# Modulated normalisation, attention across two batches, then SiLU-gated feed-forward block

A Trainium2 kernel in raw Bass, and a series of changes to it. Each change is traced through the code, then its result is given.

A first phase streams four pairs of token chunks through layer-norm statistics, computes the modulation vectors by matmul, and reduces two-by-two attention scores to per-channel coefficients. The main phase then runs eight chunks of 38 weight slots each: gate/up slots 0 to 10, down slots 11 to 18, gate/up slots 19 to 28, a tail slot 29, and down slots 30 to 37. For each slot the sync engine loads `w_raw`, the scalar engine rounds it into `w_hi`, the vector engine writes the remainder into `w_lo`, and the tensor engine multiplies from a ring of two buffers. Meanwhile the pool engine prepares the next chunk's residual in `x2_next` and its normalised input in `h_next`, with its statistics summed by two extra matmuls. Semaphore counts, offset by chunk and loop index, order every engine against the others and against itself.

## The inputs

The reference program's inputs, by name, type and shape:

~~~text
L0_attn_x: float32 [2, 2048, 1024]
L0_ffn_W_gate: float32 [2752, 1024]
L0_ffn_W_up: float32 [2752, 1024]
L0_ffn_W_down: float32 [1024, 2752]
L0_c: float32 [2, 1024]
L0_wmod: float32 [1024, 6144]
~~~

## The kernel

This version passes the check below.

~~~python
import numpy as np
import concourse.bass as bass
from concourse import mybir
from concourse.alu_op_type import AluOpType as ALU
F32 = mybir.dt.float32
F32R = mybir.dt.float32r
ACT = mybir.ActivationFunctionType
P = 128
NB = 2
D = 1024
C = 2048
F = 2752
KD = D // P
CC = 256
T = NB * CC
NCH = C // CC
NPAIR = NCH // 2
NMOD = 6
FT = F // P
TAIL = F - FT * P
assert 2 * TAIL == P
HALF0 = (FT + 1) // 2
HALF1 = FT - HALF0
HT = HALF0
assert HALF1 + 1 == HT
GU = 2 * KD * P
GUT = KD * P
DN = HT * P
NGU = FT + 1
NDN = 2 * KD
NSLOT = NGU + NDN
P_DN0 = HALF0
P_GU1 = P_DN0 + KD
P_TAIL = P_GU1 + HALF1
P_DN1 = P_TAIL + 1
assert NSLOT == P_DN1 + KD and NSLOT % 2 == 0 and NGU % 2 == 0
WPART = 512
NPART = NMOD * D // WPART
LPP = WPART // P
SQ_RING = 4
EPS = 1e-5
GATE_MIN = 0.25
SCORE_SCALE = float(np.float32(1.0) / np.sqrt(np.float32(C)))
def build(nc, x, wgu, wgut, wdn, cT, wmod, out):
    base = (nc.sbuf_base + 63) // 64 * 64
    K = 1024
    def sb(name, shape, dt, at):
        return nc.alloc_sbuf_tensor_at(name, [P] + shape, dt, offset=base + at)
    xbuf = [sb("xbuf0", [2, KD, NB, CC], F32, 76 * K), sb("xbuf1", [2, KD, NB, CC], F32, 0)]
    dbuf = sb("dbuf", [2, KD, NB, CC], F32, 32 * K)
    x2_next = sb("x2_next", [KD, NB, CC], F32, 0)
    h_next = sb("h_next", [KD, NB, CC], F32, 16 * K)
    h_hi = sb("h_hi", [HT, T], F32R, 32 * K)
    h_lo = sb("h_lo", [HT, T], F32R, 54 * K)
    xn_hi = sb("xn_hi", [KD, T], F32R, 76 * K)
    xn_lo = sb("xn_lo", [KD, T], F32R, 92 * K)
    acc = sb("acc", [KD, NB, CC], F32, 108 * K)
    wm = [sb(f"wm{r}", [KD, WPART], F32, (124 + 16 * r) * K)  for r in range(2)]
    w_hi = [sb(f"w_hi{r}", [GU], F32R, (124 + 8 * r) * K) for r in range(2)]
    w_lo = [sb(f"w_lo{r}", [GU], F32R, (140 + 8 * r) * K) for r in range(2)]
    w_raw = [sb(f"w_raw{r}", [GU], F32, (156 + 8 * r) * K) for r in range(2)]
    sq = sb("sq", [SQ_RING, T], F32, 172 * K)
    sg = [sb(f"sg{r}", [T], F32, (172 + 2 * r) * K) for r in range(2)]
    prod = sb("prod", [T], F32, 176 * K)
    at = [180 * K]
    def small(name, shape, dt=F32):
        size = int(np.prod(shape)) * 4
        t = sb(name, shape, dt, at[0])
        at[0] += (size + 31) // 32 * 32
        return t
    presum = small("presum", [2, T])
    std = small("std", [2, T])
    rstd = small("rstd", [2, T])
    mean_row = small("mean_row", [2, T])
    junk_a = small("junk_a", [2, 2, CC])
    junk_v = small("junk_v", [2, 2, CC])
    ones = small("ones", [P])
    ct = small("ct", [KD, NB])
    silu_c = small("silu_c", [KD, NB])
    eps_t = small("eps_t", [1])
    part = [small(f"part{u}", [5, KD]) for u in range(2)]
    xs = small("xs", [5, KD])
    mod = small("mod", [NMOD, NB, KD])
    ca1 = small("ca1", [NB, KD])
    cb1 = small("cb1", [NB, KD])
    gate_a = small("gate_a", [2, NB, KD])
    gate_t = small("gate_t", [2, NB, KD])
    score = small("score", [NB, NB, KD])
    prob = small("prob", [NB, NB, KD])
    tmp = [small(f"tmp{i}", [NB, KD]) for i in range(5)]
    att = small("att", [NB, NB, KD])
    coef = small("coef", [3, NB, KD])
    pool_u, pool_v = presum[:, 0, :], presum[:, 1, :]
    pool_acc = mean_row[:, 0, :]
    pool_sq = mean_row[:, 1, :]
    stat1 = junk_a[:].rearrange("p r h c -> p r (h c)")
    mean2 = std[:, 1, :]
    std2 = std[:, 0, :]
    rstd2 = rstd[:, 0, :]
    assert base + at[0] <= nc.sbuf_usable_end, (base + at[0], nc.sbuf_usable_end)
    ps = nc.alloc_psum_tensor("ps", [P, 8, T], F32)
    ps_mean, ps_var, ps_mod = [ps[:, 0, :], ps[:, 1, :]], [ps[:, 2, :], ps[:, 3, :]], ps[:, 4, :]
    ps_gate, ps_up, ps_y = [ps[:, 0, :], ps[:, 1, :]], [ps[:, 2, :], ps[:, 3, :]], [ps[:, 4, :], ps[:, 5, :]]
    ps_mean2, ps_var2 = ps[:, 6, :], ps[:, 7, :]
    stats_dram = nc.dram_tensor("stats", [NCH, 2, T], F32, kind="Internal").ap()
    sem = nc.alloc_semaphore
    c_loaded, eps_ready, ones_ready = sem("c_loaded"), sem("eps_ready"), sem("ones_ready")
    x_loaded = [[sem(f"x_loaded{u}{h}") for h in range(2)] for u in range(2)]
    presum_ready, mean_mm, mean_row_ready = sem("presum_ready"), sem("mean_mm"), sem("mean_row_ready")
    centred, sq_ready, sq_used = sem("centred"), sem("sq_ready"), sem("sq_used")
    std_ready, rstd_ready, stats_saved = sem("std_ready"), sem("rstd_ready"), sem("stats_saved")
    xhat_ready, sqsum_done, cross_done = sem("xhat_ready"), sem("sqsum_done"), sem("cross_done")
    wm_loaded = [sem(f"wm_loaded{r}") for r in range(2)]
    silu_ready, mod_done = sem("silu_ready"), sem("mod_done")
    zeroed = sem("zeroed")
    shifted, exp_done, coef_ready = sem("shifted"), sem("exp_done"), sem("coef_ready")
    u0_ready, x20_ready, d20_ready, h20_ready = sem("u0_ready"), sem("x20_ready"), sem("d20_ready"), sem("h20_ready")
    dve_chain, pool_chain, pool_passed = sem("dve_chain"), sem("pool_chain"), sem("pool_passed")
    raw_loaded = [sem(f"raw_loaded{r}") for r in range(2)]
    hi_ready, lo_ready, slot_done = sem("hi_ready"), sem("lo_ready"), sem("slot_done")
    gu_bank_free, y_bank_free = sem("gu_bank_free"), sem("y_bank_free")
    silu_done, h_hi_done, h_ready = sem("silu_done"), sem("h_hi_done"), sem("h_ready")
    xn_hi_ready, xn_ready = sem("xn_hi_ready"), sem("xn_ready")
    next_free, next_x, next_stat = sem("next_free"), sem("next_x"), sem("next_stat")
    acc_ready, out_stored = sem("acc_ready"), sem("out_stored")
    sum2_ready, sq2_ready, stat2_mm, mean20_mm = sem("sum2_ready"), sem("sq2_ready"), sem("stat2_mm"), sem("mean20_mm")
    mean2_ready, std2_ready, rstd2_ready, h_next_ready = (
        sem("mean2_ready"), sem("std2_ready"), sem("rstd2_ready"), sem("h_next_ready"))
    def bc(ap, n):
        return ap[:, None, :].broadcast_to([P, n, T])
    def tok(ap):
        return ap.rearrange("p k b c -> p k (b c)")
    def kind_of(p):
        if p < P_DN0:
            return "gu", p, GU
        if p < P_GU1:
            return "dn", p - P_DN0, DN
        if p < P_TAIL:
            return "gu", p - KD, GU
        if p == P_TAIL:
            return "tail", FT, GUT
        return "dn", p - P_DN1 + KD, DN
    STEPS = []
    for first, end in ((0, P_DN0), (P_DN0, P_GU1), (P_GU1, P_TAIL), (P_TAIL, P_DN1), (P_DN1, P_DN1 + 1), (P_DN1 + 1, NSLOT)):
        n = max(0, (end - first - 2) // 2)
        if n:
            STEPS.append((first, n, 2))
        STEPS += [(p, 1, 1) for p in range(first + 2 * n, end)]
    def steps(eng, one):
        for first, n, per in STEPS:
            if n > 1:
                with eng.Fori(0, n) as i:
                    for u in range(per):
                        one(first + u, 2 * i)
            else:
                one(first, 0)
    block = nc.Block()
    with block as block:
        @block.sync
        def _(sp):
            def load_part(w):
                if w >= 2:
                    sp.wait_ge(mod_done, w - 1)
                sp.dma_start(wm[w % 2][:], wmod[w]).then_inc(wm_loaded[w % 2], 16)
            def load_pair(a):
                if a >= 2:
                    sp.wait_ge(centred, 2 * (a - 1))
                chunk = 2 * ((a + 1) % NPAIR)
                for h in range(2):
                    sp.dma_start(tok(xbuf[a % 2][:, h]), x[chunk + h].rearrange("p (k t) -> p k t", k=KD)).then_inc(
                        x_loaded[a % 2][h], 16)
            def save_stats(a):
                chunk = 2 * ((a + 1) % NPAIR)
                sp.wait_ge(mean_row_ready, 2 * (a + 1))
                sp.dma_start(stats_dram[chunk:chunk + 2, 0, :].rearrange("(o h) t -> o h t", o=1),
                             mean_row[0:1, :, :]).then_inc(stats_saved, 16)
                sp.wait_ge(rstd_ready, 2 * (a + 1))
                sp.dma_start(stats_dram[chunk:chunk + 2, 1, :].rearrange("(o h) t -> o h t", o=1),
                             rstd[0:1, :, :]).then_inc(stats_saved, 16)
            sp.dma_start(ct[:], cT).then_inc(c_loaded, 16)
            load_pair(0)
            load_part(0)
            load_part(1)
            load_pair(1)
            per_pair = NPART // NPAIR
            for a in range(NPAIR):
                for w in range(2 + per_pair * a, min(NPART, 2 + per_pair * (a + 1))):
                    load_part(w)
                save_stats(a)
                if a + 2 < NPAIR:
                    load_pair(a + 2)
            def load_slot(p, ahead, e):
                kind, n, size = kind_of(p % NSLOT)
                r = p % 2
                if not (isinstance(e, int) and e == 0 and isinstance(ahead, int) and p < 2):
                    sp.wait_ge(lo_ready, e * NSLOT + ahead + (p - 1))
                if kind == "gu":
                    src = wgu[bass.ds(ahead + n, 1), :, :]
                elif kind == "tail":
                    src = wgut[0:1, :, :]
                else:
                    src = wdn[bass.ds(ahead + n, 1), :, :]
                sp.dma_start(w_raw[r][:, 0:size], src.rearrange("o p w -> (o p) w")).then_inc(raw_loaded[r], 16)
            load_slot(0, 0, 0)
            load_slot(1, 0, 0)
            def store(p, ahead, e):
                m = p - P_DN1
                sp.wait_ge(y_bank_free, e * NDN + ahead + (2 + KD + m + 1))
                sp.dma_start(out[bass.ds(e, 1), :, bass.ds((ahead + m) * T, T)].rearrange("o p t -> (o p) t"),
                             acc[:, bass.ds(ahead + m, 1), :, :].rearrange("p o b c -> p (o b c)")).then_inc(out_stored, 16)
            def chunk(e, last):
                def one(p, ahead):
                    if not (last and p + 2 >= NSLOT):
                        load_slot(p + 2, ahead, e)
                    if p > P_DN1:
                        store(p - 1, ahead, e)
                    if p == P_DN0 - 3 and not last:
                        sp.wait_ge(next_free, e + 1)
                        sp.dma_start(x2_next[:].rearrange("p k b c -> p (k b c)"),
                                     x[bass.ds(e + 1, 1), :, :].rearrange("o p w -> (o p) w")).then_inc(next_x, 16)
                        sp.dma_start(stat1.rearrange("p s t -> p (s t)"),
                                     stats_dram[bass.ds(e + 1, 1), :, :].rearrange("o s t -> o (s t)").broadcast_to(
                                         [P, 2 * T])).then_inc(next_stat, 16)
                steps(sp, one)
                store(NSLOT - 1, 0, e)
            sp.wait_ge(stats_saved, 32 * NPAIR)
            with sp.Fori(0, NCH - 1) as e:
                chunk(e, False)
            chunk(NCH - 1, True)
            sp.wait_ge(out_stored, 16 * KD * NCH)
        @block.gpsimd
        def _(pool):
            g = nc.gpsimd
            g.memset(ones[:], 1.0).then_inc(ones_ready, 1)
            per_half = KD - 1
            with pool.Fori(0, NPAIR // 2) as t:
                for u in range(2):
                    for h in range(2):
                        done = t * (4 * (per_half - 1)) + (2 * u + h) * (per_half - 1)
                        pool.wait_ge(x_loaded[u][h], t * 16 + 16)
                        pool.wait_ge(mean_mm, t * 4 + 2 * u)
                        xk = tok(xbuf[u][:, h])
                        for k in range(1, KD):
                            ins = g.tensor_tensor(presum[:, h, :], xk[:, 0, :] if k == 1 else presum[:, h, :], xk[:, k, :],
                                                  ALU.add)
                            if k < KD - 1:
                                ins.then_inc(pool_chain, 1)
                                pool.wait_ge(pool_chain, done + k)
                            else:
                                ins.then_inc(presum_ready, 1)
            chain0 = NPAIR * 2 * (per_half - 1)
            def chunk(e, first):
                count = [0]
                total = chunk_links
                def pause(sem_, value):
                    pool.wait_ge(sem_, value)
                    pool.sem_inc(pool_passed, 1)
                def link(ins):
                    ins.then_inc(pool_chain, 1)
                    count[0] += 1
                    pause(pool_chain, e * total + (chain0 + count[0]))
                if not first:
                    pause(out_stored, e * (16 * KD))
                    for k in range(KD):
                        ins = g.tensor_copy(tok(acc)[:, k, :], tok(x2_next)[:, k, :])
                        if k < KD - 1:
                            ins.then_inc(acc_ready, 1)
                    link(ins)
                    pool.nop().then_inc(acc_ready, 1)
                    pool.nop().then_inc(next_free, 1)
                pool.wait_ge(next_x, e * 16 + 16)
                pool.wait_ge(next_stat, e * 16 + 16)
                pool.wait_ge(xn_ready, e + 1)
                hk, xk = tok(h_next), tok(x2_next)
                for k in range(KD):
                    link(g.tensor_tensor(hk[:, k, :], xk[:, k, :], stat1[:, 0, :], ALU.subtract))
                    link(g.tensor_tensor(hk[:, k, :], hk[:, k, :], stat1[:, 1, :], ALU.mult))
                    for n in range(NB):
                        cols = slice(n * CC, (n + 1) * CC)
                        g.tensor_scalar(pool_u[:, cols], h_next[:, k, n, :], coef[:, 0, n, k:k + 1],
                                        coef[:, 2, n, k:k + 1], ALU.mult, ALU.add)
                        ins = g.tensor_scalar(pool_v[:, cols], h_next[:, k, 1 - n, :], coef[:, 1, n, k:k + 1], 0.0,
                                              ALU.mult, ALU.add)
                    link(ins)
                    link(g.tensor_tensor(pool_u, pool_u, pool_v, ALU.add))
                    link(g.tensor_tensor(xk[:, k, :], xk[:, k, :], pool_u, ALU.add))
                    if k == 0:
                        if not first:
                            pause(stat2_mm, e * 2)
                        link(g.tensor_copy(pool_acc, xk[:, 0, :]))
                    elif k < KD - 1:
                        link(g.tensor_tensor(pool_acc, pool_acc, xk[:, k, :], ALU.add))
                    else:
                        g.tensor_tensor(pool_acc, pool_acc, xk[:, k, :], ALU.add).then_inc(sum2_ready, 1)
                pool.wait_ge(mean2_ready, e + 1)
                for k in range(KD):
                    link(g.tensor_tensor(hk[:, k, :], xk[:, k, :], mean2, ALU.subtract))
                    if k == 0:
                        link(g.tensor_tensor(pool_acc, hk[:, 0, :], hk[:, 0, :], ALU.mult))
                    else:
                        link(g.tensor_tensor(pool_sq, hk[:, k, :], hk[:, k, :], ALU.mult))
                        ins = g.tensor_tensor(pool_acc, pool_acc, pool_sq, ALU.add)
                        if k < KD - 1:
                            link(ins)
                        else:
                            ins.then_inc(sq2_ready, 1)
                pool.wait_ge(rstd2_ready, e + 1)
                for k in range(KD):
                    link(g.tensor_tensor(hk[:, k, :], hk[:, k, :], rstd2, ALU.mult))
                    for n in range(NB):
                        ins = g.tensor_scalar(h_next[:, k, n, :], h_next[:, k, n, :], cb1[:, n, k:k + 1],
                                              mod[:, 3, n, k:k + 1], ALU.mult, ALU.add)
                    link(ins)
                pool.nop().then_inc(h_next_ready, 1)
                return count[0]
            chunk_links = (6 * KD - 1) + (3 * KD - 2) + 2 * KD + 1
            pool.wait_ge(coef_ready, 1)
            assert chunk(0, True) == chunk_links - 1
            chain0 -= 1
            with pool.Fori(1, NCH - 1) as e:
                n = chunk(e, False)
            assert n == chunk_links
            pool.wait_ge(out_stored, (NCH - 1) * 16 * KD)
            for k in range(KD):
                g.tensor_copy(tok(acc)[:, k, :], tok(x2_next)[:, k, :]).then_inc(acc_ready, 1)
        @block.scalar
        def _(act):
            s = nc.scalar
            act.wait_ge(c_loaded, 16)
            s.activation(silu_c[:], ct[:], ACT.Silu).then_inc(silu_ready, 1)
            act.wait_ge(eps_ready, 1)
            with act.Fori(0, NPAIR // 2) as t:
                for u in range(2):
                    for h in range(2):
                        act.wait_ge(centred, t * 4 + (2 * u + h + 1))
                        act.wait_ge(stats_saved, t * 64 + 32 * u)
                        s.mul(mean_row[0:1, h, :], ps_mean[h][0:1, :], 1.0 / D).then_inc(mean_row_ready, 1)
                        for k in range(KD):
                            n = (2 * u + h) * KD + k
                            if n >= SQ_RING:
                                act.wait_ge(sq_used, t * (4 * KD) + (n - SQ_RING + 1))
                            else:
                                act.wait_ge(sq_used, t * (4 * KD))
                            s.activation(sq[:, n % SQ_RING, :], tok(dbuf[:, h])[:, k, :], ACT.Square).then_inc(sq_ready, 1)
                    for h in range(2):
                        act.wait_ge(sq_used, t * (4 * KD) + (2 * u + h + 1) * KD)
                        s.activation(std[:, h, :], ps_var[h], ACT.Sqrt, bias=eps_t[:, 0:1], scale=1.0 / D).then_inc(
                            std_ready, 1)
                    for k in range(KD):
                        for b in range(NB):
                            act.wait_ge(xhat_ready, t * (4 * KD) + (2 * u * KD + NB * k + b + 1))
                            act.wait_ge(sqsum_done, t * (4 * KD) + max(0, 2 * u * KD + NB * k + b - 1))
                            s.activation(junk_a[:, b], dbuf[:, :, k, b, :], ACT.Square,
                                         accum_out=part[u][:, 2 + b, k:k + 1]).then_inc(sqsum_done, 1)
            act.wait_ge(shifted, 1)
            s.activation(prob[:], score[:], ACT.Exp).then_inc(exp_done, 1)
            act.wait_ge(coef_ready, 1)
            for k in range(KD):
                for n in range(NB):
                    ins = s.activation(xbuf[1][:, 1, k, n, :], dbuf[:, 0, k, n, :], ACT.Identity,
                                       bias=coef[:, 2, n, k:k + 1], scale=coef[:, 0, n, k:k + 1])
                ins.then_inc(u0_ready, 1)
            act.wait_ge(d20_ready, 1)
            for k in range(KD):
                act.wait_ge(sq_used, NCH * KD + max(0, k - SQ_RING + 1))
                s.activation(sq[:, k % SQ_RING, :], tok(dbuf[:, 1])[:, k, :], ACT.Square).then_inc(sq_ready, 1)
            act.wait_ge(sq_used, (NCH + 1) * KD)
            s.activation(std2, ps_var2, ACT.Sqrt, bias=eps_t[:, 0:1], scale=1.0 / D).then_inc(std_ready, 1)
            for k in range(KD):
                act.wait_ge(h20_ready, k + 1)
                s.copy(xn_hi[:, k, :], tok(dbuf[:, 1])[:, k, :]).then_inc(xn_hi_ready, 1)
            def split_hi(p, ahead, e):
                _, _, size = kind_of(p % NSLOT)
                r = p % 2
                act.wait_ge(raw_loaded[r], e * (8 * NSLOT) + 8 * ahead + (16 * (p // 2) + 16))
                if p >= 2:
                    act.wait_ge(slot_done, e * NSLOT + ahead + (p - 1))
                s.copy(w_hi[r][:, 0:size], w_raw[r][:, 0:size]).then_inc(hi_ready, 1)
            act.wait_ge(mod_done, NPART)
            split_hi(0, 0, 0)
            split_hi(1, 0, 0)
            def chunk(e, last):
                def one(p, ahead):
                    kind, n, _ = kind_of(p)
                    if kind != "dn":
                        rows = P if kind == "gu" else TAIL
                        act.wait_ge(slot_done, e * NSLOT + ahead + (p + 1))
                        act.wait_ge(gu_bank_free, e * NGU + ahead + (n + 1))
                        s.activation(sg[n % 2][0:rows, :], ps_gate[n % 2][0:rows, :], ACT.Silu).then_inc(silu_done, 1)
                    if not (last and p + 2 >= NSLOT):
                        split_hi(p + 2, ahead, e)
                    if p == P_DN0 - 1 and not last:
                        act.wait_ge(stat2_mm, e * 2 + 1)
                        s.mul(mean2, ps_mean2, 1.0 / D).then_inc(mean2_ready, 1)
                    if p == P_GU1 - 1 and not last:
                        act.wait_ge(stat2_mm, e * 2 + 2)
                        s.activation(std2, ps_var2, ACT.Sqrt, bias=eps_t[:, 0:1], scale=1.0 / D).then_inc(std2_ready, 1)
                    if p == P_TAIL and not last:
                        act.wait_ge(h_next_ready, e + 1)
                        for k in range(KD):
                            s.copy(xn_hi[:, k, :], tok(h_next)[:, k, :]).then_inc(xn_hi_ready, 1)
                steps(act, one)
            with act.Fori(0, NCH - 1) as e:
                chunk(e, False)
            chunk(NCH - 1, True)
        @block.vector
        def _(dve):
            v = nc.vector
            v.memset(eps_t[:], EPS).then_inc(eps_ready, 1)
            v.memset(xs[:], 0.0).then_inc(zeroed, 1)
            v.memset(part[1][:], 0.0).then_inc(zeroed, 1)
            dve.wait_ge(zeroed, 2)
            with dve.Fori(0, NPAIR // 2) as t:
                for u in range(2):
                    dve.wait_ge(sqsum_done, t * (4 * KD) + 2 * KD * u)
                    dve.wait_ge(cross_done, t * (2 * KD) + KD * u)
                    for h in range(2):
                        dve.wait_ge(mean_mm, t * 4 + (2 * u + h + 1))
                        v.scalar_tensor_tensor(tok(dbuf[:, h]), bc(ps_mean[h], KD), -1.0 / D, tok(xbuf[u][:, h]),
                                               ALU.mult, ALU.add).then_inc(centred, 1)
                    v.tensor_tensor(xs[:], xs[:], part[1 - u][:], ALU.add).then_inc(zeroed, 1)
                    for h in range(2):
                        dve.wait_ge(std_ready, t * 4 + (2 * u + h + 1))
                        dve.wait_ge(stats_saved, t * 64 + 32 * u)
                        v.reciprocal(rstd[:, h, :], std[:, h, :]).then_inc(rstd_ready, 1)
                    dve.wait_ge(rstd_ready, t * 4 + (2 * u + 2))
                    def cross(k):
                        dve.wait_ge(xhat_ready, t * (4 * KD) + (2 * u * KD + NB * (k + 1)))
                        dve.wait_ge(cross_done, t * (2 * KD) + max(0, KD * u + k - 1))
                        v.tensor_tensor_reduce(junk_v[:, k % 2], dbuf[:, :, k, 0, :], dbuf[:, :, k, 1, :], 1.0, 0.0, ALU.mult,
                                               ALU.add, accum_out=part[u][:, 4, k:k + 1]).then_inc(cross_done, 1)
                    for k in range(KD):
                        for b in range(NB):
                            v.scalar_tensor_tensor(dbuf[:, :, k, b, :], dbuf[:, :, k, b, :], 1.0,
                                                   rstd[:, :, b * CC:(b + 1) * CC], ALU.mult, ALU.mult,
                                                   accum_out=part[u][:, b, k:k + 1]).then_inc(xhat_ready, 1)
                        if k:
                            cross(k - 1)
                    cross(KD - 1)
            links = [0]
            def link(ins):
                ins.then_inc(dve_chain, 1)
                links[0] += 1
                dve.wait_ge(dve_chain, links[0])
            dve.wait_ge(mod_done, NPART)
            link(v.tensor_copy(mod[:], ps_mod[:, 0:NMOD * KD * NB].rearrange("p (i k b) -> p i b k", i=NMOD, k=KD)))
            v.tensor_scalar(ca1[:], mod[:, 1], 1.0, None, ALU.add)
            v.tensor_scalar(cb1[:], mod[:, 4], 1.0, None, ALU.add)
            for j in range(2):
                ins = v.tensor_scalar(gate_t[:, j], mod[:, 3 * j + 2], 0.0, 2.0, ALU.is_ge, ALU.mult)
            link(ins)
            link(v.tensor_scalar(gate_t[:], gate_t[:], -1.0, None, ALU.add))
            for j in range(2):
                ins = v.tensor_tensor(gate_a[:, j], mod[:, 3 * j + 2], gate_t[:, j], ALU.mult)
            link(ins)
            link(v.scalar_tensor_tensor(gate_a[:], gate_a[:], GATE_MIN, gate_t[:], ALU.max, ALU.mult))
            dve.wait_ge(sqsum_done, NPAIR * 2 * KD)
            dve.wait_ge(cross_done, NPAIR * KD)
            link(v.tensor_tensor(xs[:], xs[:], part[1][:], ALU.add))
            sa = mod[:, 0]
            w0, w1, w2, w3, w4 = (t_[:] for t_ in tmp)
            v.tensor_tensor(w0, ca1[:], xs[:, 2:4], ALU.mult)
            v.tensor_tensor(w1, sa, xs[:, 0:2], ALU.mult)
            v.tensor_tensor(w2, sa, sa, ALU.mult)
            v.tensor_tensor(w3[:, 0], ca1[:, 1], xs[:, 4], ALU.mult)
            link(v.tensor_tensor(w3[:, 1], ca1[:, 1], xs[:, 1], ALU.mult))
            v.scalar_tensor_tensor(w0, w1, 2.0, w0, ALU.mult, ALU.add)
            v.tensor_tensor(w4[:, 0], sa[:, 1], xs[:, 0], ALU.mult)
            link(v.tensor_scalar(w4[:, 1], sa[:, 1], float(C), None, ALU.mult))
            v.tensor_tensor(w0, w0, ca1[:], ALU.mult)
            link(v.tensor_tensor(w3, w3, w4, ALU.add))
            v.scalar_tensor_tensor(score[:, 0, 0], w2[:, 0], float(C), w0[:, 0], ALU.mult, ALU.add)
            v.scalar_tensor_tensor(score[:, 1, 1], w2[:, 1], float(C), w0[:, 1], ALU.mult, ALU.add)
            v.tensor_tensor(w4[:, 0], w3[:, 0], ca1[:, 0], ALU.mult)
            link(v.tensor_tensor(w4[:, 1], w3[:, 1], sa[:, 0], ALU.mult))
            v.tensor_tensor(score[:, 0, 1], w4[:, 0], w4[:, 1], ALU.add)
            link(v.tensor_tensor(score[:, 1, 0], w4[:, 0], w4[:, 1], ALU.add))
            link(v.tensor_tensor(w0, score[:, :, 0], score[:, :, 1], ALU.max))
            for m in range(NB):
                ins = v.tensor_tensor(score[:, :, m], score[:, :, m], w0, ALU.subtract)
            link(ins)
            v.tensor_scalar(score[:], score[:], SCORE_SCALE, None, ALU.mult).then_inc(shifted, 1)
            dve.wait_ge(exp_done, 1)
            link(v.tensor_tensor(w0, prob[:, :, 0], prob[:, :, 1], ALU.add))
            link(v.reciprocal(w1, w0))
            for m in range(NB):
                ins = v.tensor_tensor(prob[:, :, m], prob[:, :, m], w1, ALU.mult)
            link(ins)
            ga = gate_a[:, 0]
            for n in range(NB):
                v.scalar_tensor_tensor(att[:, n, n], prob[:, n, n], 1.0, ga[:, n], ALU.add, ALU.mult)
                ins = v.tensor_tensor(att[:, n, 1 - n], prob[:, n, 1 - n], ga[:, n], ALU.mult)
            link(ins)
            for n in range(NB):
                v.tensor_tensor(coef[:, 0, n], att[:, n, n], ca1[:, n], ALU.mult)
                v.tensor_tensor(coef[:, 1, n], att[:, n, 1 - n], ca1[:, 1 - n], ALU.mult)
                v.tensor_tensor(w2[:, n], att[:, n, n], sa[:, n], ALU.mult)
                ins = v.tensor_tensor(w3[:, n], att[:, n, 1 - n], sa[:, 1 - n], ALU.mult)
            link(ins)
            v.tensor_tensor(coef[:, 2], w2, w3, ALU.add).then_inc(coef_ready, 1)
            dve.wait_ge(coef_ready, 1)
            for k in range(KD):
                dve.wait_ge(u0_ready, k + 1)
                for n in range(NB):
                    ins = v.scalar_tensor_tensor(xbuf[1][:, 1, k, n, :], dbuf[:, 0, k, 1 - n, :], coef[:, 1, n, k:k + 1],
                                                 xbuf[1][:, 1, k, n, :], ALU.mult, ALU.add)
                link(ins)
                v.tensor_tensor(acc[:, k], xbuf[1][:, 1, k], xbuf[1][:, 0, k], ALU.add).then_inc(x20_ready, 1)
            dve.wait_ge(x20_ready, KD)
            v.nop().then_inc(next_free, 1)
            dve.wait_ge(mean20_mm, 1)
            v.scalar_tensor_tensor(tok(dbuf[:, 1]), bc(ps_mean2, KD), -1.0 / D, tok(acc), ALU.mult, ALU.add).then_inc(
                d20_ready, 1)
            dve.wait_ge(std_ready, 2 * NPAIR + 1)
            dve.wait_ge(stats_saved, 32 * NPAIR)
            link(v.reciprocal(rstd2, std2))
            for k in range(KD):
                link(v.tensor_tensor(tok(dbuf[:, 1])[:, k, :], tok(dbuf[:, 1])[:, k, :], rstd2, ALU.mult))
                for n in range(NB):
                    ins = v.tensor_scalar(dbuf[:, 1, k, n, :], dbuf[:, 1, k, n, :], cb1[:, n, k:k + 1],
                                          mod[:, 3, n, k:k + 1], ALU.mult, ALU.add)
                ins.then_inc(h20_ready, 1)
            for k in range(KD):
                dve.wait_ge(xn_hi_ready, k + 1)
                ins = v.tensor_tensor(xn_lo[:, k, :], tok(dbuf[:, 1])[:, k, :], xn_hi[:, k, :].bitcast(F32), ALU.subtract)
            ins.then_inc(xn_ready, 1)
            dve.sem_inc(gu_bank_free, 2)
            dve.sem_inc(y_bank_free, 2)
            def split_lo(p, ahead, e):
                _, _, size = kind_of(p % NSLOT)
                r = p % 2
                dve.wait_ge(hi_ready, e * NSLOT + ahead + (p + 1))
                v.tensor_tensor(w_lo[r][:, 0:size], w_raw[r][:, 0:size], w_hi[r][:, 0:size].bitcast(F32),
                                ALU.subtract).then_inc(lo_ready, 1)
            split_lo(0, 0, 0)
            split_lo(1, 0, 0)
            def chunk(e, last):
                def one(p, ahead):
                    kind, n, _ = kind_of(p)
                    if kind == "gu":
                        i = n if n < HALF0 else n - HALF0
                        tile = bass.ds(ahead + i, 1)
                        dve.wait_ge(silu_done, e * NGU + ahead + (n + 1))
                        dve.wait_ge(h_ready, e * NGU + ahead + n)
                        v.tensor_tensor(prod[:], ps_up[n % 2], sg[n % 2][:], ALU.mult).then_inc(gu_bank_free, 1)
                        dve.wait_ge(gu_bank_free, e * NGU + ahead + (n + 3))
                        v.tensor_scalar(h_hi[:, tile, :].rearrange("p o t -> p (o t)"), prod[:], 1.0, None,
                                        ALU.mult).then_inc(h_hi_done, 1)
                        dve.wait_ge(h_hi_done, e * NGU + ahead + (n + 1))
                        v.tensor_tensor(h_lo[:, tile, :].rearrange("p o t -> p (o t)"), prod[:],
                                        h_hi[:, tile, :].rearrange("p o t -> p (o t)").bitcast(F32),
                                        ALU.subtract).then_inc(h_ready, 1)
                    elif kind == "tail":
                        dve.wait_ge(silu_done, e * NGU + (n + 1))
                        dve.wait_ge(h_ready, e * NGU + n)
                        v.tensor_tensor(prod[0:TAIL, :], ps_gate[n % 2][TAIL:P, :], sg[n % 2][0:TAIL, :],
                                        ALU.mult).then_inc(gu_bank_free, 1)
                        dve.wait_ge(gu_bank_free, e * NGU + (n + 3))
                        v.tensor_scalar(h_hi[0:TAIL, HT - 1, :], prod[0:TAIL, :], 1.0, None, ALU.mult).then_inc(h_hi_done, 1)
                        dve.wait_ge(h_hi_done, e * NGU + (n + 1))
                        v.tensor_tensor(h_hi[TAIL:P, HT - 1, :], prod[0:TAIL, :], h_hi[0:TAIL, HT - 1, :].bitcast(F32),
                                        ALU.subtract).then_inc(h_ready, 1)
                    else:
                        m = n % KD
                        if n < KD:
                            dve.wait_ge(acc_ready, e * KD)
                        dve.wait_ge(slot_done, e * NSLOT + ahead + (p + 1))
                        for b in range(NB):
                            tile = acc[:, bass.ds(ahead + m, 1), b, :].rearrange("p o c -> p (o c)")
                            ins = v.scalar_tensor_tensor(tile, ps_y[n % 2][:, b * CC:(b + 1) * CC],
                                                         gate_a[:, 1, b, bass.ds(ahead + m, 1)], tile, ALU.mult, ALU.add)
                        ins.then_inc(y_bank_free, 1)
                    if not (last and p + 2 >= NSLOT):
                        split_lo(p + 2, ahead, e)
                    if p == P_GU1 - 1 and not last:
                        dve.wait_ge(std2_ready, e + 1)
                        v.reciprocal(rstd2, std2).then_inc(rstd2_ready, 1)
                    if p == P_TAIL and not last:
                        for k in range(KD):
                            dve.wait_ge(xn_hi_ready, e * KD + (KD + k + 1))
                            ins = v.tensor_tensor(xn_lo[:, k, :], tok(h_next)[:, k, :], xn_hi[:, k, :].bitcast(F32),
                                                  ALU.subtract)
                        ins.then_inc(xn_ready, 1)
                steps(dve, one)
            with dve.Fori(0, NCH - 1) as e:
                chunk(e, False)
            chunk(NCH - 1, True)
        @block.tensor
        def _(pe):
            mm = nc.tensor.matmul
            pe.wait_ge(ones_ready, 1)
            pe.wait_ge(silu_ready, 1)
            per_pair = NPART // NPAIR
            with pe.Fori(0, NPAIR // 2) as t:
                for u in range(2):
                    for h in range(2):
                        pe.wait_ge(presum_ready, t * 4 + (2 * u + h + 1))
                        pe.wait_ge(centred, t * 4 + 2 * u)
                        pe.wait_ge(mean_row_ready, t * 4 + 2 * u)
                        mm(ps_mean[h], ones[:], presum[:, h, :], start=True, stop=True).then_inc(mean_mm, 1)
                    for h in range(2):
                        pe.wait_ge(std_ready, t * 4 + 2 * u)
                        for k in range(KD):
                            n = (2 * u + h) * KD + k
                            pe.wait_ge(sq_ready, t * (4 * KD) + (n + 1))
                            mm(ps_var[h], ones[:], sq[:, n % SQ_RING, :], start=k == 0, stop=k == KD - 1).then_inc(sq_used, 1)
                    for j in range(per_pair):
                        w = per_pair * u + j
                        r = w % 2
                        pe.wait_ge(wm_loaded[r], t * (16 * per_pair) + (16 * (w // 2) + 16))
                        for l in range(LPP):
                            for k in range(KD):
                                col = t * (2 * per_pair * LPP * NB) + (w * LPP + l) * NB
                                ins = mm(ps_mod[:, bass.ds(col, NB)], wm[r][:, k, l * P:(l + 1) * P], silu_c[:, k, :],
                                         start=k == 0, stop=k == KD - 1)
                        ins.then_inc(mod_done, 1)
            for k in range(KD):
                pe.wait_ge(x20_ready, k + 1)
                ins = mm(ps_mean2, ones[:], tok(acc)[:, k, :], start=k == 0, stop=k == KD - 1)
            ins.then_inc(mean20_mm, 1)
            for k in range(KD):
                pe.wait_ge(sq_ready, NCH * KD + k + 1)
                mm(ps_var2, ones[:], sq[:, k % SQ_RING, :], start=k == 0, stop=k == KD - 1).then_inc(sq_used, 1)
            def gate_up(p, ahead, e):
                kind, n, _ = kind_of(p)
                r = p % 2
                if p < P_DN0:
                    pe.wait_ge(xn_ready, e + 1)
                pe.wait_ge(lo_ready, e * NSLOT + ahead + (p + 1))
                pe.wait_ge(gu_bank_free, e * NGU + ahead + (n + 1))
                for j, bank in enumerate((ps_gate[n % 2], ps_up[n % 2]) if kind == "gu" else (ps_gate[n % 2],)):
                    for k in range(KD):
                        w = slice((j * KD + k) * P, (j * KD + k + 1) * P)
                        mm(bank, w_hi[r][:, w], xn_hi[:, k, :], start=k == 0, stop=False)
                        mm(bank, w_hi[r][:, w], xn_lo[:, k, :], start=False, stop=False)
                        ins = mm(bank, w_lo[r][:, w], xn_hi[:, k, :], start=False, stop=k == KD - 1)
                ins.then_inc(slot_done, 1)
            def down(p, ahead, e):
                _, n, _ = kind_of(p)
                half = n // KD
                r = p % 2
                bank = ps_y[n % 2]
                pe.wait_ge(lo_ready, e * NSLOT + ahead + (p + 1))
                pe.wait_ge(y_bank_free, e * NDN + ahead + (n + 1))
                known = HALF0 if half == 0 else NGU
                pe.wait_ge(h_ready, e * NGU + (known - 1))
                for k in range(HT):
                    w = slice(k * P, (k + 1) * P)
                    if k == HT - 1:
                        pe.wait_ge(h_ready, e * NGU + known)
                    if half == 1 and k == HT - 1:
                        mm(bank, w_hi[r][:, w], h_hi[:, k, :], start=False, stop=False)
                        ins = mm(bank, w_lo[r][:, w], h_hi[:, k, :], start=False, stop=True)
                    else:
                        mm(bank, w_hi[r][:, w], h_hi[:, k, :], start=k == 0, stop=False)
                        mm(bank, w_hi[r][:, w], h_lo[:, k, :], start=False, stop=False)
                        ins = mm(bank, w_lo[r][:, w], h_hi[:, k, :], start=False, stop=k == HT - 1)
                ins.then_inc(slot_done, 1)
            def loop(slot, first, n, e):
                with pe.Fori(0, n // 2) as i:
                    for u in range(2):
                        slot(first + u, 2 * i, e)
                if n % 2:
                    slot(first + n - 1, 0, e)
            def chunk(e, last):
                loop(gate_up, 0, HALF0, e)
                if not last:
                    pe.wait_ge(sum2_ready, e + 1)
                    mm(ps_mean2, ones[:], pool_acc, start=True, stop=True).then_inc(stat2_mm, 1)
                loop(down, P_DN0, KD, e)
                if not last:
                    pe.wait_ge(sq2_ready, e + 1)
                    mm(ps_var2, ones[:], pool_acc, start=True, stop=True).then_inc(stat2_mm, 1)
                loop(gate_up, P_GU1, HALF1, e)
                gate_up(P_TAIL, 0, e)
                loop(down, P_DN1, KD, e)
            with pe.Fori(0, NCH - 1) as e:
                chunk(e, False)
            chunk(NCH - 1, True)
def chunks_of(a):
    return np.ascontiguousarray(a.reshape(NB, NCH, CC, KD, P).transpose(1, 4, 3, 0, 2)).reshape(NCH, P, KD * T)
def tiles_of(w, n):
    return w.reshape(n, KD, P).transpose(2, 1, 0)
def kernel(L0_attn_x, L0_ffn_W_gate, L0_ffn_W_up, L0_ffn_W_down, L0_c, L0_wmod):
    import concourse.bacc as bacc
    from concourse.bass_utils import run_bass_kernel_spmd
    xin, wg, wu, wd, c, wmod = (np.asarray(a) for a in (L0_attn_x, L0_ffn_W_gate, L0_ffn_W_up, L0_ffn_W_down, L0_c, L0_wmod))
    whole = FT * P
    gu = np.stack([np.stack([tiles_of(w[f * P:(f + 1) * P], P) for w in (wg, wu)], 1) for f in range(FT)])
    gut = np.concatenate([tiles_of(wg[whole:], TAIL), tiles_of(wu[whole:], TAIL)], 2)
    wdt = wd.T
    blocks = [wdt[f * P:(f + 1) * P] for f in range(FT)] + [np.concatenate([wdt[whole:], wdt[whole:]], 0)]
    halves = [np.stack(blocks[:HALF0]), np.stack(blocks[HALF0:])]
    dn = np.stack([h.reshape(HT, P, KD, P).transpose(2, 1, 0, 3) for h in halves])
    arrays = {
        "x": chunks_of(xin),
        "wgu": np.ascontiguousarray(gu).reshape(FT, P, GU),
        "wgut": np.ascontiguousarray(gut).reshape(1, P, GUT),
        "wdn": np.ascontiguousarray(dn).reshape(NDN, P, DN),
        "cT": np.ascontiguousarray(c.reshape(NB, KD, P).transpose(2, 1, 0)),
        "wmod": np.ascontiguousarray(wmod.reshape(KD, P, NPART, WPART).transpose(2, 1, 0, 3)),
    }
    nc = bacc.Bacc("TRN2", target_bir_lowering=False, num_devices=1)
    args = [nc.dram_tensor(n, a.shape, mybir.dt.from_np(a.dtype), kind="ExternalInput").ap() for n, a in arrays.items()]
    out = nc.dram_tensor("out", (NCH, P, KD * T), F32, kind="ExternalOutput").ap()
    build(nc, *args, out)
    r = run_bass_kernel_spmd(nc, [arrays], core_ids=[0])
    y = r.results[0]["out"].reshape(NCH, P, KD, NB, CC)
    return np.ascontiguousarray(y.transpose(3, 0, 4, 2, 1)).reshape(NB, C, D)
~~~

## The check

Each version is built for the chip and then run in the instruction-level simulator with its race detector on. The run must end, and the outputs must be finite and agree with the reference within bounds. A version can fail by a data race (a PSUM bank conflict among them), a semaphore race, a deadlock, NaN or inf, wrong values, a read of memory that it has not written, or a refusal by the build. The simulator fills memory that was never written with NaN and refuses most reads of bytes that still belong to an earlier tile.

## Change 1, to the kernel above

~~~diff
--- before.py
+++ after.py
@@ -389,13 +389,13 @@
                         s.activation(sg[n % 2][0:rows, :], ps_gate[n % 2][0:rows, :], ACT.Silu).then_inc(silu_done, 1)
                     if not (last and p + 2 >= NSLOT):
                         split_hi(p + 2, ahead, e)
-                    if p == P_DN0 - 1 and not last:
+                    if p == P_GU1 - 1 and not last:
                         act.wait_ge(stat2_mm, e * 2 + 1)
                         s.mul(mean2, ps_mean2, 1.0 / D).then_inc(mean2_ready, 1)
-                    if p == P_GU1 - 1 and not last:
+                    if p == P_TAIL - 2 and not last:
                         act.wait_ge(stat2_mm, e * 2 + 2)
                         s.activation(std2, ps_var2, ACT.Sqrt, bias=eps_t[:, 0:1], scale=1.0 / D).then_inc(std2_ready, 1)
-                    if p == P_TAIL and not last:
+                    if p == P_DN1 and not last:
                         act.wait_ge(h_next_ready, e + 1)
                         for k in range(KD):
                             s.copy(xn_hi[:, k, :], tok(h_next)[:, k, :]).then_inc(xn_hi_ready, 1)
@@ -526,6 +526,8 @@
             ins.then_inc(xn_ready, 1)
             dve.sem_inc(gu_bank_free, 2)
             dve.sem_inc(y_bank_free, 2)
+            dve.sem_inc(h_ready, 1)
+            dve.sem_inc(acc_ready, KD)
             def split_lo(p, ahead, e):
                 _, _, size = kind_of(p % NSLOT)
                 r = p % 2
~~~

This moves the scalar engine's mean2, std2 and xn_hi work to slots P_GU1 - 1, P_TAIL - 2 and P_DN1, and has the vector engine pre-increment h_ready by 1 and acc_ready by KD. Two things are to be checked: whether std2_ready, awaited by the vector engine at P_GU1 - 1, can rise before that engine's later slots run, and whether each h_ready wait still implies the h_hi and h_lo writes it guards.

The scalar engine now raises `std2_ready` under `p == P_TAIL - 2`, slot 27, after that slot's own wait for `slot_done` of 28. The vector engine awaits it at slot 18, when it has issued `split_lo` for slots 0 to 20, so in chunk 0 `lo_ready` stops at 21. The matmuls of slot 21 need 22, so the scalar engine never passes slot 21. That wait cannot be met, and it lies at slot 18.

The second place fails sooner. `dve.sem_inc(h_ready, 1)` sets the count to 1 with no tile written, and tile n still waits by `dve.wait_ge(h_ready, e * NGU + ahead + n)`. Tile 0 writes `prod`, waits for `h_hi_done`, then issues the `h_lo` subtract, which reads `prod` and would take `h_ready` to 2. Tile 1 asks for 1, which holds already, and its `silu_done` wait covers no vector instruction later than `split_lo` for slot 1. Its multiply into `prod` is therefore unordered with tile 0's subtract still reading `prod`. This data race comes at slot 1 of chunk 0, before slot 18 is reached.

Verdict: it fails with a data race.

Result: the version failed with a data race.

~~~text
RaceCondition: Single-core race (core 0)
WRITE(prod_70) without proper synchronization with prior op READ(prod_70) which is DVE instruction #261, but this WRITE is only synchronized with DVE instructions through #260.
Prior Instruction I-2719 : DVE TensorTensor out=[dt.float32r@h_lo_55_set:R[DVE_tmp_2720][[5632, 128], [1, 512]]] in=[dt.float32@prod_70_set:[[512, 128], [1, 512]], dt.float32@h_hi_54_set:R[DVE_tmp_2715][[5632, 128], [1, 512]]] op=AluOpType.subtract  update:S[h_ready]++1
Current Instruction I-2734 : DVE TensorTensor wait:S[h_ready]>=R[DVE_tmp_2703] out=[dt.float32@prod_70_set:[[512, 128], [1, 512]]] in=[dt.float32@ps_set+1536:[[4096, 128], [1, 512]], dt.float32@sg1_69_set:[[512, 128], [1, 512]]] op=AluOpType.mult  update:S[gu_bank_free]++1
~~~

## Change 2, to the kernel above

~~~diff
--- before.py
+++ after.py
@@ -141,7 +141,7 @@
             return "tail", FT, GUT
         return "dn", p - P_DN1 + KD, DN
     STEPS = []
-    for first, end in ((0, P_DN0), (P_DN0, P_GU1), (P_GU1, P_TAIL), (P_TAIL, P_DN1), (P_DN1, P_DN1 + 1), (P_DN1 + 1, NSLOT)):
+    for first, end in ((0, 2), (2, P_DN0), (P_DN0, P_GU1), (P_GU1, P_TAIL), (P_TAIL, P_DN1), (P_DN1, P_DN1 + 1), (P_DN1 + 1, NSLOT)):
         n = max(0, (end - first - 2) // 2)
         if n:
             STEPS.append((first, n, 2))
~~~

This splits the first STEPS range at slot 2, so that slots 0 and 1 are emitted singly and the loop for the first gate/up slots starts at 2. Two things are to be checked: whether slots 0 to P_DN0 - 1 are each visited once with the right parity and ahead, and whether load_slot, split_hi and split_lo for p + 2 keep one kind across every iteration of the new loop.

Range (0, 2) gives n = 0, so `STEPS` gets slots 0 and 1 singly. Range (2, 11) gives n = (11 - 2 - 2) // 2 = 3, an entry (2, 3, 2), and singles 8, 9 and 10. The loop passes p = 2 and p = 3 with `ahead` = 0, 2, 4, which are slots 2 to 7. Each of the eleven slots is thus visited once and in order. Since `ahead` is even, `p % 2` and `n % 2` name the same buffers and banks as the true slot number.

Inside the loop `p + 2` is 4 or 5, and with `ahead` up to 4 it reaches slot 9. `kind_of` calls every slot below `P_DN0` = 11 "gu", so source and size hold in all three trips. Slots 9 and 10 prefetch slots 11 and 12, which are "dn", as singles. The count for `raw_loaded` at p = 4 is 8 * ahead + 48: 48, 64 and 80, which are the third, fourth and fifth loads into that buffer. The tests for `P_DN0 - 3` and `P_DN0 - 1` still fall on singles 8 and 10.

Verdict: it passes the check.

Result: the version passed the check.

## Change 3, on top of change 2

~~~diff
--- before.py
+++ after.py
@@ -389,13 +389,13 @@
                         s.activation(sg[n % 2][0:rows, :], ps_gate[n % 2][0:rows, :], ACT.Silu).then_inc(silu_done, 1)
                     if not (last and p + 2 >= NSLOT):
                         split_hi(p + 2, ahead, e)
-                    if p == P_DN0 - 1 and not last:
+                    if p == P_GU1 - 1 and not last:
                         act.wait_ge(stat2_mm, e * 2 + 1)
                         s.mul(mean2, ps_mean2, 1.0 / D).then_inc(mean2_ready, 1)
-                    if p == P_GU1 - 1 and not last:
+                    if p == P_TAIL - 2 and not last:
                         act.wait_ge(stat2_mm, e * 2 + 2)
                         s.activation(std2, ps_var2, ACT.Sqrt, bias=eps_t[:, 0:1], scale=1.0 / D).then_inc(std2_ready, 1)
-                    if p == P_TAIL and not last:
+                    if p == P_DN1 and not last:
                         act.wait_ge(h_next_ready, e + 1)
                         for k in range(KD):
                             s.copy(xn_hi[:, k, :], tok(h_next)[:, k, :]).then_inc(xn_hi_ready, 1)
@@ -526,6 +526,8 @@
             ins.then_inc(xn_ready, 1)
             dve.sem_inc(gu_bank_free, 2)
             dve.sem_inc(y_bank_free, 2)
+            dve.sem_inc(h_ready, 1)
+            dve.sem_inc(acc_ready, KD)
             def split_lo(p, ahead, e):
                 _, _, size = kind_of(p % NSLOT)
                 r = p % 2
@@ -541,7 +543,7 @@
                         i = n if n < HALF0 else n - HALF0
                         tile = bass.ds(ahead + i, 1)
                         dve.wait_ge(silu_done, e * NGU + ahead + (n + 1))
-                        dve.wait_ge(h_ready, e * NGU + ahead + n)
+                        dve.wait_ge(h_ready, e * NGU + ahead + (n + 1))
                         v.tensor_tensor(prod[:], ps_up[n % 2], sg[n % 2][:], ALU.mult).then_inc(gu_bank_free, 1)
                         dve.wait_ge(gu_bank_free, e * NGU + ahead + (n + 3))
                         v.tensor_scalar(h_hi[:, tile, :].rearrange("p o t -> p (o t)"), prod[:], 1.0, None,
@@ -552,7 +554,7 @@
                                         ALU.subtract).then_inc(h_ready, 1)
                     elif kind == "tail":
                         dve.wait_ge(silu_done, e * NGU + (n + 1))
-                        dve.wait_ge(h_ready, e * NGU + n)
+                        dve.wait_ge(h_ready, e * NGU + (n + 1))
                         v.tensor_tensor(prod[0:TAIL, :], ps_gate[n % 2][TAIL:P, :], sg[n % 2][0:TAIL, :],
                                         ALU.mult).then_inc(gu_bank_free, 1)
                         dve.wait_ge(gu_bank_free, e * NGU + (n + 3))
@@ -563,7 +565,7 @@
                     else:
                         m = n % KD
                         if n < KD:
-                            dve.wait_ge(acc_ready, e * KD)
+                            dve.wait_ge(acc_ready, e * KD + KD)
                         dve.wait_ge(slot_done, e * NSLOT + ahead + (p + 1))
                         for b in range(NB):
                             tile = acc[:, bass.ds(ahead + m, 1), b, :].rearrange("p o c -> p (o c)")
@@ -572,10 +574,10 @@
                         ins.then_inc(y_bank_free, 1)
                     if not (last and p + 2 >= NSLOT):
                         split_lo(p + 2, ahead, e)
-                    if p == P_GU1 - 1 and not last:
+                    if p == P_TAIL - 2 and not last:
                         dve.wait_ge(std2_ready, e + 1)
                         v.reciprocal(rstd2, std2).then_inc(rstd2_ready, 1)
-                    if p == P_TAIL and not last:
+                    if p == P_DN1 and not last:
                         for k in range(KD):
                             dve.wait_ge(xn_hi_ready, e * KD + (KD + k + 1))
                             ins = v.tensor_tensor(xn_lo[:, k, :], tok(h_next)[:, k, :], xn_hi[:, k, :].bitcast(F32),
@@ -643,11 +645,11 @@
                 pe.wait_ge(lo_ready, e * NSLOT + ahead + (p + 1))
                 pe.wait_ge(y_bank_free, e * NDN + ahead + (n + 1))
                 known = HALF0 if half == 0 else NGU
-                pe.wait_ge(h_ready, e * NGU + (known - 1))
+                pe.wait_ge(h_ready, e * NGU + known)
                 for k in range(HT):
                     w = slice(k * P, (k + 1) * P)
                     if k == HT - 1:
-                        pe.wait_ge(h_ready, e * NGU + known)
+                        pe.wait_ge(h_ready, e * NGU + (known + 1))
                     if half == 1 and k == HT - 1:
                         mm(bank, w_hi[r][:, w], h_hi[:, k, :], start=False, stop=False)
                         ins = mm(bank, w_lo[r][:, w], h_hi[:, k, :], start=False, stop=True)
@@ -664,14 +666,15 @@
                     slot(first + n - 1, 0, e)
             def chunk(e, last):
                 loop(gate_up, 0, HALF0, e)
+                loop(down, P_DN0, KD, e)
                 if not last:
                     pe.wait_ge(sum2_ready, e + 1)
                     mm(ps_mean2, ones[:], pool_acc, start=True, stop=True).then_inc(stat2_mm, 1)
-                loop(down, P_DN0, KD, e)
+                loop(gate_up, P_GU1, HALF1 - 1, e)
                 if not last:
                     pe.wait_ge(sq2_ready, e + 1)
                     mm(ps_var2, ones[:], pool_acc, start=True, stop=True).then_inc(stat2_mm, 1)
-                loop(gate_up, P_GU1, HALF1, e)
+                gate_up(P_TAIL - 1, 0, e)
                 gate_up(P_TAIL, 0, e)
                 loop(down, P_DN1, KD, e)
             with pe.Fori(0, NCH - 1) as e:
~~~

This moves the next-chunk statistics, reciprocal and xn_hi/xn_lo work to later slots on three engines, and starts h_ready at 1 and acc_ready at KD with raised waits. Two things are to be checked: whether every h_ready and acc_ready threshold matches its initial increment, and whether the new places of the stat2_mm matmuls, of the scalar engine's mean2_ready increment and of the std2_ready and xn_hi_ready waits form no cycle.

`h_ready` starts at 1 and gains 22 per chunk. Tile n waits for `e * NGU + ahead + (n + 1)`, which is n tiles of this chunk finished, and the tail does the same with n = 21. `down` waits for `known`, meaning 10 or 21 tiles, and at `k == HT - 1` for all 11 or 22. `acc_ready` starts at 8 and gains 8 from the pool engine in each chunk from 1, so `e * KD + KD` means that chunk e's copies are done.

The first `stat2_mm` matmul follows slot 18 and needs only `sum2_ready`, which the pool engine derives from loads and earlier chunks. The scalar engine takes it at slot 18 and raises `mean2_ready`; `sq2_ready` follows. The second matmul follows slot 27, where both split engines have already issued slot 29, so slots 28 and 29 have weights. `std2_ready`, `rstd2_ready` and `h_next_ready` follow in turn.

At slot 30 `split_hi` for slot 32 awaits `slot_done` of 31, past the tail's `xn_hi` reads. Slot 30 needs `lo_ready` 31, given at vector slot 28, and `y_bank_free` 9 of 10. No wait depends on a later slot.

Verdict: it passes the check.

Result: the version passed the check.

## Change 4, on top of change 3

~~~diff
--- before.py
+++ after.py
@@ -214,7 +214,7 @@
                         load_slot(p + 2, ahead, e)
                     if p > P_DN1:
                         store(p - 1, ahead, e)
-                    if p == P_DN0 - 3 and not last:
+                    if p == 1 and not last:
                         sp.wait_ge(next_free, e + 1)
                         sp.dma_start(x2_next[:].rearrange("p k b c -> p (k b c)"),
                                      x[bass.ds(e + 1, 1), :, :].rearrange("o p w -> (o p) w")).then_inc(next_x, 16)
~~~

This makes the sync engine issue the next chunk's x2_next and stat1 loads at slot 1 instead of slot P_DN0 - 3. Two things are to be checked: whether next_free at e + 1 follows the last read of the old x2_next and stat1 contents, and whether the pool engine can raise next_free without any weight load or store that the sync queue issues after that wait.

For e of at least 1, only the pool engine reads `x2_next`. It copies the eight slices into `acc`, `link(ins)` waits for the eighth, and then a nop raises `next_free`. The Trainium skill's "GPSIMD Engine Reference" says each core takes its instructions in turn and one completes when all eight cores are done, so the eighth copy covers the seven before it. `stat1` was last read in the pool engine's first pass of the previous chunk, under `link`. In chunk 0 the vector engine raises `next_free` after `sqsum_done` of 64, the last write to `junk_a`, and after `x20_ready` of 8, the last read of `xbuf[1]`.

Before waiting at slot 1 the sync queue has issued loads through slot 3 and every store of earlier chunks. The pool engine asks for `out_stored` of e * 128, which is eight stores of 16 per earlier chunk. The last of those stores awaited all 16 `y_bank_free` increments, so the vector engine had passed slot 27 and raised `rstd2_ready`. The pool engine can finish the previous chunk, copy and raise `next_free` with nothing issued after the wait.

Verdict: it passes the check.

Result: the version passed the check.

## Change 5, on top of change 2

~~~diff
--- before.py
+++ after.py
@@ -141,7 +141,7 @@
             return "tail", FT, GUT
         return "dn", p - P_DN1 + KD, DN
     STEPS = []
-    for first, end in ((0, 2), (2, P_DN0), (P_DN0, P_GU1), (P_GU1, P_TAIL), (P_TAIL, P_DN1), (P_DN1, P_DN1 + 1), (P_DN1 + 1, NSLOT)):
+    for first, end in ((0, P_DN0), (P_DN0, P_GU1), (P_GU1, P_TAIL), (P_TAIL, P_DN1), (P_DN1, NSLOT)):
         n = max(0, (end - first - 2) // 2)
         if n:
             STEPS.append((first, n, 2))
@@ -395,8 +395,9 @@
                     if p == P_GU1 - 1 and not last:
                         act.wait_ge(stat2_mm, e * 2 + 2)
                         s.activation(std2, ps_var2, ACT.Sqrt, bias=eps_t[:, 0:1], scale=1.0 / D).then_inc(std2_ready, 1)
-                    if p == P_TAIL and not last:
+                    if p == P_DN1 and not last:
                         act.wait_ge(h_next_ready, e + 1)
+                        act.wait_ge(slot_done, e * NSLOT + (P_TAIL + 1))
                         for k in range(KD):
                             s.copy(xn_hi[:, k, :], tok(h_next)[:, k, :]).then_inc(xn_hi_ready, 1)
                 steps(act, one)
@@ -562,7 +563,7 @@
                                         ALU.subtract).then_inc(h_ready, 1)
                     else:
                         m = n % KD
-                        if n < KD:
+                        if p == P_DN0 and not (isinstance(e, int) and e == 0):
                             dve.wait_ge(acc_ready, e * KD)
                         dve.wait_ge(slot_done, e * NSLOT + ahead + (p + 1))
                         for b in range(NB):
@@ -575,7 +576,7 @@
                     if p == P_GU1 - 1 and not last:
                         dve.wait_ge(std2_ready, e + 1)
                         v.reciprocal(rstd2, std2).then_inc(rstd2_ready, 1)
-                    if p == P_TAIL and not last:
+                    if p == P_DN1 and not last:
                         for k in range(KD):
                             dve.wait_ge(xn_hi_ready, e * KD + (KD + k + 1))
                             ins = v.tensor_tensor(xn_lo[:, k, :], tok(h_next)[:, k, :], xn_hi[:, k, :].bitcast(F32),
~~~

This regroups STEPS so that P_DN1 to NSLOT is one range, moves the xn_hi and xn_lo work to P_DN1 with an added slot_done wait, and narrows the acc_ready wait. Two things are to be checked: whether the blocks under p == P_DN1 run exactly once per chunk, and whether the p > P_DN1 test in the sync engine still issues store for every m.

Range (30, 38) gives n = (38 - 30 - 2) // 2 = 3, so `STEPS` holds (30, 3, 2) and singles 36 and 37. In that loop p is 30 or 31 while `ahead` runs 0, 2, 4. `p == P_DN1` is decided on p alone, so both blocks are in the loop body and run three times a chunk.

In trip 0 the vector engine issues `split_lo` for slot 32, then the `xn_lo` subtracts that read `xn_hi`. In trip 1 the scalar engine's `split_hi` takes slot 34, needing `lo_ready` 33 through the load and `slot_done` 33. Both follow from that `split_lo` and from slot 30's accumulation, all ahead of the subtracts. `h_next_ready` and the added `slot_done` count of 30 hold already. The second copy into `xn_hi[:, 0, :]` is unordered with the subtract reading it: a data race in chunk 0.

`p > P_DN1` is true in the loop only for p = 31, so m = 1 and m = 3 are never stored. That leaves `out_stored` at 96 of 128, which first matters in chunk 1, after the race.

Verdict: it fails with a data race.

Result: the version failed with a data race.

~~~text
RaceCondition: Single-core race (core 0)
WRITE(xn_hi_56) without proper synchronization with prior op READ(xn_hi_56) which is DVE instruction #375, but this WRITE is only synchronized with DVE instructions through #374.
Prior Instruction I-2986 : DVE TensorTensor wait:S[xn_hi_ready]>=R[DVE_tmp_2983] out=[dt.float32r@xn_lo_57_set:[[4096, 128], [1, 512]]] in=[dt.float32@h_next_53_set:[[4096, 128], [1, 512]], dt.float32@xn_hi_56_set:[[4096, 128], [1, 512]]] op=AluOpType.subtract 
Current Instruction I-2050 : ACT TensorCopy wait:S[slot_done]>=R[Activation_tmp_2016] out=[dt.float32r@xn_hi_56_set:[[4096, 128], [1, 512]]] in=[dt.float32@h_next_53_set:[[4096, 128], [1, 512]]]  update:S[xn_hi_ready]++1
~~~

## Change 6, on top of change 3

~~~diff
--- before.py
+++ after.py
@@ -214,7 +214,7 @@
                         load_slot(p + 2, ahead, e)
                     if p > P_DN1:
                         store(p - 1, ahead, e)
-                    if p == P_DN0 - 3 and not last:
+                    if p == 1 and not last:
                         sp.wait_ge(next_free, e + 1)
                         sp.dma_start(x2_next[:].rearrange("p k b c -> p (k b c)"),
                                      x[bass.ds(e + 1, 1), :, :].rearrange("o p w -> (o p) w")).then_inc(next_x, 16)
@@ -670,11 +670,11 @@
                 if not last:
                     pe.wait_ge(sum2_ready, e + 1)
                     mm(ps_mean2, ones[:], pool_acc, start=True, stop=True).then_inc(stat2_mm, 1)
-                loop(gate_up, P_GU1, HALF1 - 1, e)
+                loop(down, P_DN0, KD, e)
                 if not last:
                     pe.wait_ge(sq2_ready, e + 1)
                     mm(ps_var2, ones[:], pool_acc, start=True, stop=True).then_inc(stat2_mm, 1)
-                gate_up(P_TAIL - 1, 0, e)
+                loop(gate_up, P_GU1, HALF1, e)
                 gate_up(P_TAIL, 0, e)
                 loop(down, P_DN1, KD, e)
             with pe.Fori(0, NCH - 1) as e:
~~~

This issues the next-chunk loads at slot 1 and edits the tensor engine's chunk, placing loop(down, P_DN0, KD, e) between the statistics matmuls and one full P_GU1 loop after them. Two things are to be checked: whether that chunk runs each slot exactly once, in the order slot_done waits assume, and whether sq2_ready can rise while the tensor engine has yet to start slot P_GU1.

`chunk` on the tensor engine now reads `loop(gate_up, 0, HALF0, e)`, `loop(down, P_DN0, KD, e)`, the mean matmul, `loop(down, P_DN0, KD, e)` again, the variance matmul, then slots 19 to 37. Slots 11 to 18 run twice. Once the first pass has finished slot 17, `slot_done` is 18 in chunk 0. That is what the scalar engine's `split_hi` for slot 19 awaits, and slot 19 is odd, so it writes all 2048 columns of `w_hi[1]`.

The second pass opens with slot 11, r = 1. Its waits are `lo_ready` 12, `y_bank_free` 1 and `h_ready` 11, all met since the first pass; none covers slot 19, as a `lo_ready` of 20 would. Its first matmul, with `w_hi[r][:, w]` at k = 0, reads `w_hi[1]` unordered with that write. This is a data race, and the bytes belong to slot 19, not slot 11.

`sq2_ready` needs `mean2_ready`, raised at scalar slot 18 after `split_hi` for slot 20, which asks for `slot_done` 19. The first pass supplies 19, so `sq2_ready` does not depend on slot 19, and the second place holds.

Verdict: it fails with a data race.

Result: the version failed with a data race.

~~~text
RaceCondition: Single-core race (core 0)
READ(w_hi1_62) without proper synchronization with prior op WRITE(w_hi1_62) which is Activation instruction #210, but this READ is only synchronized with Activation instructions through #209.
Prior Instruction I-2013 : ACT TensorCopy wait:S[slot_done]>=R[Activation_tmp_2010] out=[dt.float32r@w_hi1_62_set:[[2048, 128], [1, 2048]]] in=[dt.float32@w_raw1_66_set:[[2048, 128], [1, 2048]]]  update:S[hi_ready]++1
Current Instruction I-4477 :  PE Matmult wait:S[h_ready]>=R[PE_tmp_4305] out=[dt.float32@ps_set+2048:[[4096, 128], [1, 512]]] in=[dt.float32r@h_hi_54_set:[[5632, 128], [1, 512]], dt.float32r@w_hi1_62_set:[[2048, 128], [1, 128]]] start_tensor_calc=True stop_tensor_calc=False tile_size=(128, 128) tile_position=(0, 0) 
~~~

## Change 7, to the kernel above

~~~diff
--- before.py
+++ after.py
@@ -395,8 +395,9 @@
                     if p == P_GU1 - 1 and not last:
                         act.wait_ge(stat2_mm, e * 2 + 2)
                         s.activation(std2, ps_var2, ACT.Sqrt, bias=eps_t[:, 0:1], scale=1.0 / D).then_inc(std2_ready, 1)
-                    if p == P_TAIL and not last:
+                    if p == P_DN1 and not last:
                         act.wait_ge(h_next_ready, e + 1)
+                        act.wait_ge(slot_done, e * NSLOT + (P_TAIL + 1))
                         for k in range(KD):
                             s.copy(xn_hi[:, k, :], tok(h_next)[:, k, :]).then_inc(xn_hi_ready, 1)
                 steps(act, one)
~~~

This moves the scalar engine's xn_hi copies from slot P_TAIL to slot P_DN1 and adds a slot_done wait for the tail slot before them. Two things are to be checked: whether xn_hi_ready, which the vector engine still awaits at P_TAIL, can rise without that engine's later slots, and whether the tail's matmul reads of xn_hi and xn_lo end before either buffer is rewritten.

At slot 29 the vector engine writes the tail's `h_hi` halves, issues `split_lo` for slot 31, and only then waits for `xn_hi_ready`. By then `lo_ready` is 32 in the chunk and `h_ready` will reach 22. At slot 30 the scalar engine first runs `split_hi` for slot 32. That needs a load asking for `lo_ready` 31, and `slot_done` 31. Slot 30's matmuls need `lo_ready` 31, `h_ready` 22 and `y_bank_free` 9, of which 2 + 8 = 10 are present. `h_next_ready` comes from the pool engine, whose `rstd2_ready` was raised at vector slot 18. So the copies run while the vector engine stands at slot 29, and its wait is met.

The tail's last matmul carries the increment that takes `slot_done` to `e * NSLOT + (P_TAIL + 1)`, 30 in the chunk. The Trainium skill's "TensorE: Matmul & The Clock Gate" says matmuls complete in program order, so that count ends every tail read of `xn_hi` and `xn_lo`. The scalar engine waits for it before the copies. The vector engine's subtract for k writes `xn_lo` only after copy k has raised `xn_hi_ready`, so it too follows the tail.

Verdict: it passes the check.

Result: the version passed the check.
